# A change to a kernel

A Trainium2 kernel in raw Bass. Each change is traced through the code before it is run; then its result is given, and at the end why.

## The inputs

From the reference program:

~~~python
kernel_name = 'mk_cond_seq_d4_seqx_r4_bf9d7d'
~~~

The reference program's inputs, by name, type and shape:

~~~text
x: float32 [4, 512, 288]
cond_1152: float32 [4, 288]
L0_cond_w_adaln: float32 [288, 1728]
L0_cond_b_adaln: float32 [1728]
L0_cond_w_qkv: float32 [288, 864]
L0_cond_b_qkv: float32 [864]
L0_cond_w_proj: float32 [288, 288]
L0_cond_b_proj: float32 [288]
L0_cond_w_gate: float32 [288, 4]
L0_cond_w1: float32 [4, 288, 1152]
L0_cond_b1: float32 [4, 1152]
L0_cond_w2: float32 [4, 1152, 288]
L0_cond_b2: float32 [4, 288]
L1_cond_qkv_w: float32 [288, 864]
L1_cond_qkv_b: float32 [864]
L1_cond_out_w: float32 [288, 288]
L1_cond_out_b: float32 [288]
L1_cond_w1: float32 [288, 1152]
L1_cond_b1: float32 [1152]
L1_cond_w2: float32 [1152, 288]
L1_cond_b2: float32 [288]
L1_cond_ada_w: float32 [288, 1728]
L1_cond_ada_b: float32 [1728]
L2_cond_W_qkv: float32 [288, 864]
L2_cond_b_qkv: float32 [864]
L2_cond_W_proj: float32 [288, 288]
L2_cond_b_proj: float32 [288]
L2_cond_W_fc1: float32 [288, 1152]
L2_cond_b_fc1: float32 [1152]
L2_cond_W_fc2: float32 [1152, 288]
L2_cond_b_fc2: float32 [288]
L2_cond_W_ada: float32 [288, 1728]
L2_cond_b_ada: float32 [1728]
L3_cond_P: float32 [288, 64]
L3_cond_W: float32 [2016, 288]
L3_cond_b: float32 [2016]
~~~

## The kernel

This version passes the check below. Parts that the changes do not touch are left out, as marked.

~~~python
import concourse.bass as bass
from concourse import mybir
from contextlib import ExitStack
F32 = mybir.dt.float32
F32R = mybir.dt.float32r
BF16 = mybir.dt.bfloat16
I32 = mybir.dt.int32
ALU = mybir.AluOpType
ACT = mybir.ActivationFunctionType
AX = mybir.AxisListType
ADD = bass.bass_isa.ReduceOp.add
B, N, C = 4, 512, 288
TOK = B * N
HEADS, HD = 16, 18
HID = 4 * C
EXPERTS = 4
LAYERS = 3
P = 128
TT = N // P
NT = TOK // P
KC = C // P
TAIL = C - KC * P
T3 = 3 * TAIL
TB = T3 + 2
HG = HEADS // 4
QKC = 2 * C
QN = (QKC + P - 1) // P
HM = HID // P
STK = 6 * HD
MODW = 3 * C // 2
# ... lines 31 to 33 left out
UNITS = B * HM
# ... lines 35 to 41 left out
SQUARINGS = 16
RSQRT_SEED = float(0x5F3759DF - (1 << 30) - (1 << 22))
# ... lines 44 to 55 stand in the diff
FIRST = len(TAIL_STEPS) - O_STEPS
def build(nc, x, cond, layers, l3_P, l3_W, l3_b, out):
    ctx = ExitStack()
    with ctx:
        BASE = (nc.sbuf_base + 31) // 32 * 32
        top = [BASE]
        def at(name, shape, dt, offset):
            return nc.alloc_sbuf_tensor_at(name, shape, dt, offset=offset)
# ... lines 64 to 73 left out
        XR = new("residual", [P, NT, C], F32)
        xo = region(2 * KC * TOK * 4)
        XS = at("x_split", [P, B, 2, KC, N], F32R, xo)
        OT = at("o_t", [P, B * HG, N], F32, xo)
        XT = new("x_tail", [TB, TOK], F32R)
        ra = region(32768)
# ... lines 80 to 82 left out
        OH_ = at("o_hi", [P, KC, N], F32R, ra + 5632)
        FX = at("x_mod", [P, KC + 1, N], F32, ra + 16384)
        OL = at("o_lo", [P, KC, N], F32R, ra + 22528)
        OX = at("o_tail", [TB, N], F32R, ra + 26624)
        QR = at("qk_r", [P, 2, N], F32, ra + 28672)
# ... lines 88 to 102 left out
        GG = at("u_rot", [P, KC + 1, B * D3], F32, UT0 + 4352)
        rb = region(59392)
# ... lines 105 to 114 stand in the diff
        W2H = at("w2_hi", [P, HM, C], F32R, rb + 23040)
        W2L = at("w2_lo", [P, HM, C], F32R, rb + 33408)
        TA = at("attn_branch", [P, 2, C], F32, rb + 56064)
        HH = at("hid_hi", [P, 3, N], F32R, rb + 43776)
# ... lines 119 to 125 stand in the diff
        RAWP = RAWB[:, 0:3 * C].rearrange("p (k n) -> p k n", k=3)
        RAW2 = RAWB[:, :].rearrange("p (k n) -> p k n", k=HM)
        WPH = new("wproj_hi", [P, KC, C], F32R)
        WPL = new("wproj_lo", [P, KC, C], F32R)
        WPT = new("wproj_tail", [TB, C], F32R)
        GMSA = new("gate_msa", [P, B, C], F32)
# ... lines 132 to 138 stand in the diff
        RST = new("rstd", [P, NT], F32)
        RSH = new("minus_half_var", [P, TT], F32)
# ... lines 141 to 145 left out
        SC = new("silu_c", [97, 3, B], F32)
# ... lines 147 to 158 left out
        QX = new("qr_rows", [D3, 2, C], F32)
# ... lines 160 to 172 left out
        psum = ctx.enter_context(nc.psum_tensor("psum", [P, 8, 512], F32))
        def bk(i):
            return psum[:, i, :]
        QKD = [nc.dram_tensor(f"qk_parts_d{l}", [3, B, QKC, N], BF16, kind="Internal").ap() for l in range(LAYERS)]
        ONED = nc.dram_tensor("ones_d", [HG, 16, P], BF16, kind="Internal").ap()
        GD = [nc.dram_tensor(f"mods_d{l}", [6, B, C], F32, kind="Internal").ap() for l in range(LAYERS)]
        VD = nc.dram_tensor("skew_d", [B, SKEW], F32, kind="Internal").ap()
        SCD = nc.dram_tensor("silu_d", [B, C], F32, kind="Internal").ap()
        def sem(name):
            return ctx.enter_context(nc.semaphore(name))
        s_x = [sem(f"x_loaded{b}") for b in range(B)]
        s_in = sem("cond_loaded")
        s_ra = sem("raw_a_loaded")
        s_rb = sem("raw_b_loaded")
        s_wg = sem("wgate_loaded")
        s_cst = sem("constants_made")
# ... lines 189 to 195 stand in the diff
        s_gd = sem("gate_rows_stored")
        s_gm = sem("gate_msa_loaded")
        s_gl = sem("gate_mlp_loaded")
        s_mc_ = sem("mod_cols_made")
        s_wsp = sem("weight_hi_made")
# ... lines 201 to 204 left out
        s_fx = sem("x_modulated")
# ... lines 206 to 208 left out
        s_p1 = sem("qk_part0")
        s_r1 = sem("qk_rest")
        s_p2 = sem("qk_part1")
        s_p3 = sem("qk_part2")
        s_pd = [sem(f"qk_parts_stored{i}") for i in range(PARTS)]
        s_vm = sem("v_products")
        s_v = sem("v_copied")
        s_one = sem("ones_stored")
        s_or = sem("ones_row_loaded")
# ... lines 218 to 232 left out
        s_xr = sem("ffn_added")
# ... lines 234 to 243 left out
        s_ev = sem("ffn_copied")
# ... lines 245 to 263 left out
        s_fin = sem("last_added")
        s_out = sem("stored")
# ... lines 266 to 277 stand in the diff
            return 6 if u < UNITS - HM else 2
        def steps_beside(j):
# ... lines 280 to 293 left out
        def sets_of(l):
            return [f for f, (a, _) in enumerate(SETS) if a == l]
        def steps_of(l):
            return UNITS * len(sets_of(l))
        def split_pieces(l, j):
            f, u = first_set(l) + j // UNITS, j % UNITS
            pieces, more = [], f != sets_of(l)[-1]
            if more and u >= UNITS - HM:
                pieces.append(("1", f + 1, u - (UNITS - HM)))
            if more and u >= UNITS - HM + 3:
                pieces.append(("2", f + 1, u - (UNITS - HM + 3)))
            if f != first_set(l) and u < 3:
                pieces.append(("2", f, HM - 3 + u))
# ... lines 307 to 318 stand in the diff
        def loads(order):
            total, res = 0, {}
# ... lines 321 to 334 left out
        RA, RB = loads(order_a), loads(order_b)
        def split_terms(H, L, T, XHi, XLo, XTa, wc, xc, tail):
            terms = []
            for c in range(KC):
                terms += [(H[:, c, wc], XHi[:, c, xc]), (L[:, c, wc], XHi[:, c, xc]), (H[:, c, wc], XLo[:, c, xc])]
            return terms + [(T[0:tail, wc], XTa[0:tail, xc])]
        def ada(l):
            return [ADA0, ADA[1]] if l == 0 else ADA
        def gate_rows(g):
            return (slice(0, B), 4, slice(192 * g, 192 * g + C))
        QKV_CHUNKS = [(RAWQ[:, c, :], WQH[:, c, :]) for c in range(KC)] + [(RAWQ[0:TB, KC, :], WQT[:, :])]
        def qkv_cols(w, i, by_channel):
            cols = w[:, C * i:C * (i + 1)]
            if i == 2:
                return cols
            if by_channel:
                return cols.rearrange("p (g d h) -> p g d h", g=HG, h=4)
            return cols.rearrange("p (g h d) -> p g d h", g=HG, d=HD)
        block = ctx.enter_context(nc.Block())
        @block.sync
        def _(sp):
# ... lines 356 to 373 left out
            def load_w1(f):
                w1, b1, _, _ = ffn_weights(f)
                load_k288(RAW1, w1, b1, s_ra)
            def load_w2(f):
                _, _, w2, b2 = ffn_weights(f)
                sp.dma_start(RAW2, w2.rearrange("(k p) n -> p k n", p=P)).then_inc(s_rb, 16)
# ... lines 380 to 389 stand in the diff
                        dst = MODC[:, l, :, 2 * h:2 * h + 2, :].rearrange("p c v b -> p c (v b)")
                        for c in range(KC):
                            sp.dma_start(dst[:, c, :], src[:, :, P * c:P * c + P].rearrange("v b p -> p (v b)")).then_inc(s_ml, 16)
# ... lines 393 to 399 stand in the diff
                    sp.dma_start(SC[0:96, k, :], cond[:, 96 * k:96 * k + 96].rearrange("b p -> p b")).then_inc(s_in, 16)
            load_ada(0, 0)
            for b in range(B):
                sp.dma_start(XR[:, TT * b:TT * b + TT, :], x_v[b]).then_inc(s_x[b], 16)
                if b == 1:
                    sp.wait_ge(s_ra, RA["a", 0])
                    load_k288(RAWQ, layers[0]["qkv_w"], layers[0]["qkv_b"], s_ra)
# ... lines 407 to 416 left out
            with nc.allow_non_contiguous_dma("columns of the condition"):
                for k in range(3):
                    sp.dma_start(SCD[:, 96 * k:96 * k + 96].rearrange("b p -> p b"), SC[0:96, k, :]).then_inc(s_scd, 16)
            for l in range(LAYERS):
# ... lines 421 to 423 left out
                def load_stacks(bb, g):
                    for j, q, count in PART_RUNS:
                        place = slice(HD * j, HD * (j + count))
                        rows = [QKD[l][:, bass.ds(bb, 1), C * w + 4 * HD * g:C * w + 4 * HD * (g + 1), :].rearrange("a o (d h) t -> a (o d) (h t)", h=4) for w in range(2)]
                        sp.dma_start(Q6[place, g, :, :].rearrange("p h t -> p (h t)"), rows[0][q:q + 1].to_broadcast([count, HD, 4 * N]).rearrange("a d n -> d a n")).then_inc(s_ld[g], 16)
                        sp.dma_start(K6[place, g, :, :].rearrange("p h t -> p (h t)"), rows[1][0:count].rearrange("a d n -> d a n")).then_inc(s_ld[g], 16)
                def parts_stored(b):
                    for i in range(PARTS):
                        sp.wait_ge(s_pd[i], 16 * parts_in(l, b, i))
                ones = ONED.rearrange("g a p -> g (a p)").rearrange("(o g) (h n) -> o g h n", o=1, h=4)
                for b in range(B):
                    for m in range(QN):
# ... lines 436 to 454 stand in the diff
                        store_gates(0)
                def place_max(bb, g):
# ... lines 457 to 468 left out
                def ffn_loads():
                    if l + 1 < LAYERS:
                        store_gates(l + 1)
                        sp.wait_ge(s_mod, l + 2)
                    else:
                        sp.wait_ge(s_wl, split_no["p", l] + 1)
                    load_w1(f0)
# ... lines 476 to 482 stand in the diff
                        if not (last and g == 3):
                            place_max(bb + (g + 1) // 4, (g + 1) % 4)
                        if not (last and g >= 1) and not (g == 0 and beside):
                            sp.wait_ge(s_st, 256 * l + 16 * (4 * bb + g) + 1)
                            load_stacks(bb + (g + 3) // 4, (g + 3) % 4)
                        if g == 0 and beside:
                            beside()
# ... lines 490 to 495 left out
                for f in sets_of(l):
# ... lines 497 to 503 left out
                    if not last:
                        if f >= 1:
                            sp.wait_ge(s_ev, 16 * f)
# ... lines 507 to 509 left out
                    if f == f0 and l + 1 < LAYERS:
                        sp.wait_ge(s_xa, NT * (l + 1))
                        load_gate(l + 1, 0)
                    if f == V_SET - 1:
                        sp.wait_ge(s_lo, tn(0, 2, B - 1) + 1)
# ... lines 515 to 525 left out
                                sp.dma_start(UO[i:i + 1, :, i + 1:D3], VD[:, o:o + D3 - 1 - i].unsqueeze(0)).then_inc(s_uo, 16)
# ... lines 527 to 535 stand in the diff
                sp.dma_start(out_v[b], XR[:, TT * b:TT * b + TT, :]).then_inc(s_out, 16)
            sp.wait_ge(s_out, 16 * B)
        @block.gpsimd
        def _(gp):
# ... lines 540 to 560 left out
            def reflector(k):
                n, col = C - k, slice(k, k + 1)
                rows, pivot = QX[:, 0, k:C], QX[:, 1, 0:n]
# ... lines 564 to 615 left out
        def _(act):
            def mod_row(g):
                if g == 0:
                    act.wait_ge(s_m0, 2)
# ... lines 620 to 636 stand in the diff
                    act.activation(H[:, :, :], raw, ACT.Copy).then_inc(s_wsp, 1)
                else:
                    act.activation(H[:, :, :], raw[:, 0:KC, :], ACT.Copy)
                    act.activation(T[0:TB, :], raw[0:TB, KC, :], ACT.Copy).then_inc(s_wsp, 1)
            def split_hi_tile(kind, f, m):
                if kind == "1":
                    if m == 0:
                        act.wait_ge(s_ra, RA["1", f])
                    cols = slice(P * m, P * m + P)
                    act.activation(W1H[:, :, cols], RAW1[:, 0:KC, cols], ACT.Copy)
                    act.activation(W1T[0:TB, cols], RAW1[0:TB, KC, cols], ACT.Copy).then_inc(s_wsp, 1)
                else:
                    if m == 0:
                        act.wait_ge(s_rb, RB["2", f])
                    if m < HM - 1:
                        act.wait_ge(s_h2, (HM - 1) * (B * f - 1) + m + 1)
                    else:
                        act.wait_ge(s_f2, NT * f)
                    act.activation(W2H[:, m, :], RAW2[:, m, :], ACT.Copy).then_inc(s_wsp, 1)
            def turned(l, s, b, chunks=range(KC + 1)):
                n = tn(l, s, b)
                for c in chunks:
                    rows = P if c < KC else T3
                    act.wait_ge(s_tr, 3 * n + c + 1)
                    if n >= 1:
                        act.wait_ge(s_lo, n)
                    src = psum[0:rows, CHUNK_BANK[c], :]
                    if s == 1:
                        act.activation(FX[0:rows, c, :], src, ACT.Copy).then_inc(s_fx, 1)
                    else:
                        act.activation(FX[0:rows, c, :], src, ACT.Identity,
                                       bias=MODC[0:rows, l, c, s, b:b + 1], scale=MODC[0:rows, l, c, s + 1, b:b + 1]).then_inc(s_fx, 1)
                    act.wait_ge(s_fx, 3 * n + c + 1)
                    if s == 1:
                        if b >= 1:
                            act.wait_ge(s_pj, NT * l + TT * b)
                        dst = OH_[:, c, :] if c < KC else OX[0:T3, :]
                    else:
                        dst = XS[:, b, 0, c, :] if c < KC else XT[0:T3, N * b:N * b + N]
                    act.activation(dst, FX[0:rows, c, :], ACT.Copy).then_inc(s_hi, 1)
# ... lines 677 to 692 stand in the diff
                    qk_part1(i)
                    values(l, b, (0, 1))
                values(l, b, (2, 3))
            def values(l, b, tiles):
                for t in tiles:
                    i = NT * l + TT * b + t
                    act.wait_ge(s_vm, i + 1)
                    act.activation(V[:, TT * b + t, :], psum[:, 5 + i % 2, 0:C], ACT.Copy).then_inc(s_v, 1)
            def o_t(l, i):
                act.wait_ge(s_av, 64 * l + 4 * i + 4)
                act.activation(OT[:, bass.ds(i, 1), :].rearrange("p o n -> p (o n)"), bk(6), ACT.Copy).then_inc(s_ot, 1)
            def attention(l, bb, g, first=False):
                i = 4 * bb + g
                for v in range(16):
# ... lines 707 to 709 left out
                    if v == 8 and first:
                        for k in range(PARTS):
                            act.wait_ge(s_pd[k], 16 * parts_in(l, B - 1, k))
# ... lines 713 to 715 left out
            act.wait_ge(s_in, 48)
# ... lines 717 to 723 stand in the diff
                    mod_row(0)
                    qk_parts(l, 0)
                    turned(l, 0, 2)
                    mod_row(1)
                    qk_parts(l, 1)
                    turned(l, 0, 3)
                    act.wait_ge(s_wg, 64)
                    act.activation(WGH[:, :, :], WGR[:, 0:KC, :], ACT.Copy)
# ... lines 732 to 741 stand in the diff
                    mod_rows(l + 1)
# ... lines 743 to 748 left out
                f0, J = first_set(l), steps_of(l)
                act.wait_ge(s_ra, RA["1", f0])
# ... lines 751 to 753 left out
                for j in range(FIRST, J):
# ... lines 755 to 761 left out
                    if j == FIRST:
                        act.activation(W1T[0:TB, :], RAW1[0:TB, KC, :], ACT.Copy).then_inc(s_wsp, 1)
                    for b, k in steps_beside(j):
                        if k in (2, 8):
                            turned(l, 1 if k == 2 else 2, b, (0, 1))
                        if k in (3, 9):
                            turned(l, 1 if k == 3 else 2, b, (2,))
                    if j == -1:
                        act.activation(SCT[:, 0, :], SCT[:, 1, :], ACT.Gelu_apprx_tanh)
                        split_hi("2", f0, RAW2, W2H, None, s_rb, RB["2", f0])
                    for piece in split_pieces(l, j) if j >= 0 else ():
                        split_hi_tile(*piece)
                    if l == 0 and 0 <= j < UNITS and j % HM == 7:
# ... lines 775 to 780 stand in the diff
                        for b, first in enumerate(NEXT_UNIT):
                            if u == first + 2:
                                if b == 0:
                                    act.wait_ge(s_mc_, l + 3)
                                turned(l + 1, 0, b, (0, 1))
                            if u == first + 3:
                                turned(l + 1, 0, b, (2,))
            def last_x(b):
                for c in range(KC + 1):
                    rows = P if c < KC else TAIL
# ... lines 791 to 793 left out
                    act.activation(FX[0:rows, c, :], psum[0:rows, c, :], ACT.Copy).then_inc(s_zf, 1)
            last_x(0)
            for b in range(B):
# ... lines 797 to 799 left out
                act.activation(ZT[:, :], psum[0:D3, 3, :], ACT.Copy).then_inc(s_zc, 1)
# ... lines 801 to 803 left out
        def _(pe):
            def products(dst, terms, stop=True):
                for n, (a, r) in enumerate(terms):
                    i = pe.matmul(dst, a, r, start=(n == 0), stop=(n == len(terms) - 1))
                return i
# ... lines 809 to 812 left out
            def mod(n):
                if n == 0:
                    pe.wait_ge(s_ra, RA["a", 0])
                if n == MOD_HALF:
                    pe.wait_ge(s_rb, RB["a", 0])
                    pe.wait_ge(s_gr, 1)
                    pe.wait_ge(s_pt, 1)
                if n < 4 * (KC + 1):
                    v, c = divmod(n, KC + 1)
                    vec = (0, 1, 3, 4)[v]
                    rows = P if c < KC else TAIL
# ... lines 824 to 830 left out
                for k in range(3):
                    K = 97 if k == 0 else 96
                    w, c_ = ada(0)[vec // 3][0:K, k, cols], SC[0:K, k, :]
                    lhs, rhs = (w, c_) if n < 4 * (KC + 1) else (c_, w)
                    i = pe.matmul(psum[place], lhs, rhs, start=(k == 0), stop=(k == 2))
                if n in (MOD_HALF - 1, FIRST_MODS[-1]):
# ... lines 837 to 860 stand in the diff
                    rows = P if c < KC else T3
                    if c == 0:
                        pe.wait_ge(s_xn, n + 1)
                        if n >= 1:
                            pe.wait_ge(s_fx, 3 * n)
                    if c == 1 and l == 0 and s == 2 and b >= 1:
                        pe.wait_ge(s_lc, b)
                    if c == 2:
                        pe.wait_ge(s_fx, 3 * n + 1)
                    for t in range(TT):
                        i = pe.transpose(psum[0:rows, CHUNK_BANK[c], P * t:P * t + P], XN[n % 2][:, t, P * c:P * c + rows], IDN[:, :])
                    i.then_inc(s_tr, 1)
            def qkv(l, b, beside=None):
                pe.wait_ge(s_lo, tn(l, 0, b) + 1)
                for m in range(QN):
                    i = QN * (B * l + b) + m
                    if b == 0 and m == 0:
                        pe.wait_ge(s_wl, split_no["q", l, KC] + 1)
                    if b == 0 and m == KC:
                        pe.wait_ge(s_wl, split_no["q", l, 2 * KC + 1] + 1)
# ... lines 881 to 894 stand in the diff
                        pe.wait_ge(s_v, i - 1)
                    terms = split_terms(WQH, WQL, WQT, XS[:, b, 0], XS[:, b, 1], XT[:, N * b:N * b + N],
# ... lines 897 to 904 stand in the diff
                need = 128 * l + u
                if need > 0:
                    pe.wait_ge(s_mx, need)
                for j in range(2):
                    qt = 2 * (u % 2) + j
                    mm = pe.matmul(psum[:, 2 + j, :], Q6[0:STK, 0, u // 2, P * qt:P * qt + P], K6[0:STK, 0, u // 2, :], start=True, stop=True)
                mm.then_inc(s_s, 1)
# ... lines 912 to 1047 left out
            def u_step(n):
# ... lines 1049 to 1071 left out
                else:
                    for c in range(KC + 1):
                        rows = P if c < KC else TAIL
# ... lines 1075 to 1082 left out
            def turn_last(b):
                pe.wait_ge(s_xr, NT * (len(SETS) - 1) + TT * (b + 1))
                if b == 0:
                    pe.wait_ge(s_g, UNITS * len(SETS))
                    pe.wait_ge(s_pv, EXPM_STEPS + U_STEPS)
                for c in range(KC + 1):
                    rows = P if c < KC else TAIL
# ... lines 1090 to 1094 left out
            def change_last(b):
                pe.wait_ge(s_zc, b + 1)
                for t in range(TT):
                    if b == 0:
                        pe.wait_ge(s_ev, NT * len(SETS))
# ... lines 1100 to 1106 left out
            for l in range(LAYERS):
                if l == 0:
# ... lines 1109 to 1112 left out
                    turn(l, 0, 2)
                    for n in LAST_MODS:
                        mod(n)
                    qkv(l, 1)
                    turn(l, 0, 3)
# ... lines 1118 to 1131 stand in the diff
                attention(l, 0, 0, first=True)
                with pe.Fori(0, B - 1) as bb:
# ... lines 1134 to 1139 left out
                f0, J = first_set(l), steps_of(l)
# ... lines 1141 to 1164 left out
            for b in range(B):
                pe.wait_ge(s_zf, 3 * b + 3)
                for c in range(KC + 1):
                    rows = P if c < KC else TAIL
# ... lines 1169 to 1174 left out
        def _(dve):
# ... lines 1176 to 1180 left out
            def mods(vecs):
                early = 0 in vecs
# ... lines 1183 to 1195 left out
            def split_lo_qkv(l, w):
                for n, (raw, H) in enumerate(QKV_CHUNKS):
                    dve.wait_ge(s_wsp, split_no["q", l, (KC + 1) * w + n] + 1)
                    if n < KC:
                        L, rows = WQL[:, n, :], slice(0, P)
                    else:
                        L, rows = WQT[:, :], slice(2 * TAIL, T3 + 1)
                    dve.tensor_tensor(qkv_cols(L[rows], w, True), qkv_cols(raw[rows], w, False),
                                      qkv_cols(H[rows], w, True).bitcast(F32), ALU.subtract).then_inc(s_wl, 1)
# ... lines 1205 to 1212 left out
            def stats(b, l, s, tiles=range(TT)):
                for t in tiles:
                    i = dve.bn_stats(BN6[:, t, :], XR[:, TT * b + t, :])
                link(i)
                for t in tiles:
                    i = dve.bn_aggr(MV[:, TT * b + t, :], BN6[:, t, :])
                if tiles[-1] == TT - 1:
                    link(i)
                    rsqrt(slice(TT * b, TT * b + TT))
# ... lines 1222 to 1228 left out
            def normalise(l, s, b):
                n = tn(l, s, b)
                if s == 2 and b == 0:
                    dve.wait_ge(s_st, 256 * (l + 1))
                if n >= 2:
                    dve.wait_ge(s_tr, 3 * (n - 1))
                for t in range(TT):
                    i = dve.tensor_scalar(XN[n % 2][:, t, 0:C], XR[:, TT * b + t, :], MV[:, TT * b + t, 0:1], RST[:, TT * b + t:TT * b + t + 1],
                                          ALU.subtract, ALU.mult)
                link(i)
                tails(n)
# ... lines 1240 to 1243 left out
            def low(l, s, b):
                n = tn(l, s, b)
                dve.wait_ge(s_hi, 3 * n + 2)
                if s == 1:
                    H, L, T, cols = OH_[:, :, :], OL[:, :, :], OX, slice(0, N)
                    if b == 0:
                        dve.memset(OX[T3:TB, :].bitcast(F32), 1.0)
                    if b >= 1:
                        dve.wait_ge(s_pj, NT * l + TT * b)
                else:
                    H, L, T, cols = XS[:, b, 0], XS[:, b, 1], XT, slice(N * b, N * b + N)
                dve.tensor_tensor(L, FX[:, 0:KC, :], H.bitcast(F32), ALU.subtract)
                dve.wait_ge(s_hi, 3 * n + 3)
                dve.tensor_tensor(T[TAIL:2 * TAIL, cols], FX[TAIL:2 * TAIL, KC, :], T[TAIL:2 * TAIL, cols].bitcast(F32), ALU.subtract).then_inc(s_lo, 1)
# ... lines 1258 to 1282 stand in the diff
                dve.wait_ge(s_s, 128 * l + 8 * i + u + 1)
                o = 2 * (u % 2) if bank is None else bank
                dve.tensor_reduce(MX[:, g % 2, 2 * u:2 * u + 2], psum[:, o:o + 2, :], AX.X, ALU.max, negate=True).then_inc(s_mx, 1)
# ... lines 1286 to 1301 left out
            def o_rows(l, b, tiles):
# ... lines 1303 to 1315 left out
                if tiles[-1] == TT - 1:
                    dve.wait_ge(s_on, NT * l + TT * b + TT)
                    tails(n)
            def turned_o(l, chunks):
                n = tn(l, 1, 0)
                for c in chunks:
                    rows = P if c < KC else T3
# ... lines 1323 to 1329 left out
            def attn_add(l, b, tiles):
# ... lines 1331 to 1337 left out
                rows = XR[:, TT * b + tiles[0]:TT * b + tiles[-1] + 1, :]
# ... lines 1339 to 1358 left out
            def gate_ranks(b):
# ... lines 1360 to 1372 left out
                dve.tensor_tensor(lg, lg, cmp.unsqueeze(2).to_broadcast([P, TT, EXPERTS]), ALU.subtract).then_inc(s_cw, 1)
# ... lines 1374 to 1380 left out
            def split_lo_tile(kind, f, m):
                dve.wait_ge(s_wsp, split_done(kind, f, m))
                if kind == "2":
                    dve.tensor_tensor(W2L[:, m, :], RAW2[:, m, :], W2H[:, m, :].bitcast(F32), ALU.subtract).then_inc(s_wl, 1)
# ... lines 1385 to 1387 left out
                dve.tensor_tensor(W1T[2 * TAIL:T3 + 1, cols], RAW1[2 * TAIL:T3 + 1, KC, cols], W1T[2 * TAIL:T3 + 1, cols].bitcast(F32), ALU.subtract).then_inc(s_wl, 1)
            def hidden_parts(f, u):
# ... lines 1390 to 1401 left out
                dve.tensor_tensor(HL[:, m % 3, :], HF[:, i % 2, :], HH[:, m % 3, :].bitcast(F32), ALU.subtract).then_inc(s_h, 1)
            def ffn_take(f, b):
                grp = B * f + b
                l = SETS[f][0]
# ... lines 1406 to 1412 stand in the diff
            def ffn_add(f, b):
                l, e = SETS[f]
                if b == 0 and e == 0:
                    dve.wait_ge(s_gl, 16 * (l + 1))
                dve.wait_ge(s_ev, TT * (B * f + b + 1))
                for t in range(TT):
                    w = CW[:, TT * b + t, e:e + 1] if l == 0 else 1.0
                    i = dve.scalar_tensor_tensor(T1[:, t, :], T1[:, t, :], w, GMLP[:, b, :], ALU.mult, ALU.mult)
                link(i)
                dve.tensor_tensor(XR[:, TT * b:TT * b + TT, :], XR[:, TT * b:TT * b + TT, :], T1[:, :, :], ALU.add).then_inc(s_xr, TT)
                dve.wait_ge(s_xr, NT * f + TT * (b + 1))
                if f == sets_of(l)[-1] and l + 1 < LAYERS and b < B - 1:
                    stats(b, l + 1, 0)
# ... lines 1426 to 1511 left out
            dve.memset(XT[T3:TB, :].bitcast(F32), 1.0).then_inc(s_cst, 1)
# ... lines 1513 to 1525 left out
            for l in range(LAYERS):
                if l == 0:
                    split_lo_qkv(l, 0)
                    low(l, 0, 0)
                    split_lo_qkv(l, 1)
# ... lines 1531 to 1537 stand in the diff
                    low(l, 0, 2)
                    mods((2, 3))
                    normalise(l, 0, 3)
                    qkv(l, 1)
                    low(l, 0, 3)
                    dve.wait_ge(s_ce, 1)
                    dve.tensor_tensor(WGL[:, :, :], WGR[:, 0:KC, :], WGH[:, :, :].bitcast(F32), ALU.subtract)
                    dve.tensor_tensor(WGT[2 * TAIL:T3, :], WGR[2 * TAIL:T3, KC, :], WGT[2 * TAIL:T3, :].bitcast(F32), ALU.subtract).then_inc(s_wl2, 1)
# ... lines 1546 to 1558 stand in the diff
                dve.wait_ge(s_v, NT * (l + 1))
                stage(l, 0, 0)
                for u in range(8):
                    row_max(l, 0, 1, u)
# ... lines 1563 to 1565 left out
                f0, J = first_set(l), steps_of(l)
                for j in range(FIRST, J):
# ... lines 1568 to 1588 left out
                    if j == HM // 2 and l + 1 < LAYERS:
                        mod_cols(l + 1)
                    if l == 0 and 0 <= j < UNITS and j % HM == 5:
# ... lines 1592 to 1597 stand in the diff
                        for b, first in enumerate(NEXT_UNIT):
                            if u == first:
                                normalise(l + 1, 0, b)
                            if u == first + 3:
                                low(l + 1, 0, b)
# ... lines 1603 to 1641 left out
~~~

## The check

Each version is built for the chip and then run in the instruction-level simulator with its race detector on. The run must end, and the outputs must be finite and agree with the reference within bounds. A version can fail by a data race, a semaphore race, a deadlock, NaN or inf, wrong values, a read of memory that it has not written, or a refusal by the build. The simulator fills memory that was never written with NaN and refuses most reads of bytes that still belong to an earlier tile.

## Change 1, to the kernel above

~~~diff
--- before.py
+++ after.py
@@ -44,12 +44,12 @@
 RSQRT_STEPS = 3
 TINY = 1e-37
 CHUNK_BANK = (2, 3, 2)
-QK_BANK = (0, 1, 7)
 V_SET, EXPM_SET, U_SET = 1, 2, 5
 EXPM_UNIT, U_UNIT = 15, UNITS - HM
 PARTS = 5
 O_STEPS = 11
 NEXT_UNIT = (25, 27, 32)
+QKV_UNIT = (30, 32, 33)
 TAIL_STEPS = {(2, 2): 0, (2, 5): 1, (3, 0): 2, (3, 2): 3, (3, 4): 4, (3, 6): 5}
 P_UNIT = 31
 W1_UNIT = 8 - O_STEPS
@@ -105,10 +105,10 @@
         PE_ = at("probs", [P, TT, 4, N], F32, rb)
         VST = at("v_stage", [P, HG, TT, 4, 32], F32, rb + 32768)
         V = at("v", [P, NT, C], F32, rb + 40960)
-        WQH = at("wqkv_hi", [P, KC, 3 * C], F32R, rb)
-        WQL = at("wqkv_lo", [P, KC, 3 * C], F32R, rb + 6912)
-        WQT = at("wqkv_tail", [TB, 3 * C], F32R, rb + 13824)
-        PT = at("qk_parts", [P, PARTS, 3, N], BF16, rb + 17408)
+        WQH = at("wqkv_hi", [P, KC, HID], F32R, rb)
+        WQL = at("wqkv_lo", [P, KC, HID], F32R, rb + 9216)
+        WQT = at("wqkv_tail", [TB, HID], F32R, rb + 18432)
+        PT = [at("qk_parts", [P, 3, 3, N], BF16, rb + 23040), at("qk_parts_more", [P, 2, 3, N], BF16, ra + 22528)]
         W1H = at("w1_hi", [P, KC, HID], F32R, rb)
         W1L = at("w1_lo", [P, KC, HID], F32R, rb + 9216)
         W1T = at("w1_tail", [TB, HID], F32R, rb + 18432)
@@ -119,7 +119,7 @@
         HL = at("hid_lo", [P, 3, N], F32R, rb + 49920)
         RAWA = new("raw_a", [P, 3 * HID], F32)
         RAWB = new("raw_b", [P, HM * C], F32)
-        ADA0 = at("ada0", [P, 3, 3 * C], F32, rb + 17408)
+        ADA0 = at("ada0", [P, 3, 3 * C], F32, rb + 23040)
         ADA = [RAWA[:, 0:9 * C].rearrange("p (k n) -> p k n", k=3), RAWB[:, :].rearrange("p (k n) -> p k n", k=3)]
         RAWQ = RAWA[:, 0:9 * C].rearrange("p (k n) -> p k n", k=3)
         RAW1 = RAWA[:, :].rearrange("p (k n) -> p k n", k=3)
@@ -132,7 +132,8 @@
         GMLP = new("gate_mlp", [P, B, C], F32)
         B2B = new("b2_rows", [P, 2, C], F32)
         T1 = new("branch", [P, TT, C], F32)
-        GROW = at("mod_rows", [B, 6, C], F32, top[0] - TT * C * 4 - 2 * C * 4)
+        GROW = at("mod_rows", [P, MODW], F32, top[0] - TT * C * 4)
+        GATES = at("gate_rows", [B, 2, C], F32, top[0] - TT * C * 4 + MODW * 4)
         MODC = new("mod_cols", [P, LAYERS, KC + 1, 4, B], F32)
         MV = new("ln_stats", [P, NT, 2], F32)
         BN6 = new("bn6", [P, TT, 6], F32)
@@ -189,7 +190,6 @@
         s_sce = sem("exp_of_minus_c")
         s_sc = sem("silu_made")
         s_m0 = sem("first_mod_products")
-        s_mp = sem("mod_row_products")
         s_ml = sem("mod_cols_loaded")
         s_mod = sem("mod_products")
         s_gr = sem("gate_rows_copied")
@@ -266,12 +266,22 @@
         LOAD = 16 * 2 * len(PART_RUNS)
         def tn(l, s, b):
             return 12 * l + (b if s == 0 else 3 + s + 2 * b)
-        def qk_bank(b, m):
-            return QK_BANK[(QN * b + m) % 3]
+        def qk_bank(l, b, m):
+            return (0, 1, 3 if l >= 1 and b == 0 else 7)[(QN * b + m) % 3]
         def chunk(m):
             return min(P, QKC - P * m)
+        def part_slot(i):
+            b, m = i // QN % B, i % QN
+            return m % 3 if b == B - 1 else m
+        def part(i):
+            k = part_slot(i)
+            return PT[k // 3][0:chunk(i % QN), k % 3]
+        def parts_before(i, k):
+            return sum(part_slot(n) == k for n in range(i))
         def parts_in(l, b, k):
-            return (QN * (B * l + b + 1) - k + PARTS - 1) // PARTS
+            return parts_before(QN * (B * l + b + 1), k)
+        def mods_stored(l):
+            return 16 * (1 + 8 * l)
         def rows_copied(l):
             return 2 + 4 * l
         def add_unit(u):
@@ -307,12 +317,14 @@
             return pieces
         events = []
         for l in range(LAYERS):
-            events += [("q", l, i) for i in range(3 * (KC + 1))] + ([("p", l)] if l == 0 else [])
+            if l == 0:
+                events += [("q", l, i) for i in range(3 * (KC + 1))] + [("p", l)]
             events += [("1", first_set(l)), ("2", first_set(l))]
             for j in range(steps_of(l)):
                 events += split_pieces(l, j)
             if l + 1 < LAYERS:
-                events.append(("p", l + 1))
+                events += [("q", l + 1, i) for i in range(KC + 1)] + [("p", l + 1)]
+                events += [("q", l + 1, i) for i in range(KC + 1, 3 * (KC + 1))]
         split_no = {k: i for i, k in enumerate(events)}
         def split_done(kind, f, m):
             return split_no[(kind, f, m) if (kind, f, m) in split_no else (kind, f)] + 1
@@ -380,10 +392,15 @@
                 sp.dma_start(B2B[:, f % 2, :], b2.partition_broadcast(P)).then_inc(s_b2[f % 2], 16)
             def store_gates(l):
                 sp.wait_ge(s_gr, rows_copied(l))
-                vecs = slice(2, 6, 3) if l == 0 else slice(0, 6)
-                sp.dma_start(GD[l][vecs].rearrange("v b c -> b v c"), GROW[:, vecs, :]).then_inc(s_gd, 16)
+                if l == 0:
+                    sp.dma_start(GD[l][2:6:3].rearrange("v b c -> b v c"), GATES[:, :, :]).then_inc(s_gd, 16)
+                    return
+                for n in range(4):
+                    v, a = divmod(MODW * n, C)
+                    sp.dma_start(GD[l][v, :, a:C], GROW[32 * n:32 * n + B, 0:C - a]).then_inc(s_gd, 16)
+                    sp.dma_start(GD[l][v + 1, :, 0:MODW - C + a], GROW[32 * n:32 * n + B, C - a:MODW]).then_inc(s_gd, 16)
             def load_mods(l):
-                sp.wait_ge(s_gd, 16 * (l + 1))
+                sp.wait_ge(s_gd, mods_stored(l))
                 with nc.allow_non_contiguous_dma("columns of the modulation"):
                     for h in range(2):
                         src = GD[l][3 * h:3 * h + 2]
@@ -393,7 +410,7 @@
                         for r in range(3):
                             sp.dma_start(dst[r * TAIL:(r + 1) * TAIL, KC, :], src[:, :, KC * P:C].rearrange("v b p -> p (v b)")).then_inc(s_ml, 16)
             def load_gate(l, g):
-                sp.wait_ge(s_gd, 16 * (l + 1))
+                sp.wait_ge(s_gd, mods_stored(l))
                 sp.dma_start((GMSA, GMLP)[g][:, :, :], GD[l][2 + 3 * g].partition_broadcast(P)).then_inc((s_gm, s_gl)[g], 16)
             with nc.allow_non_contiguous_dma("columns of the condition"):
                 for k in range(3):
@@ -436,19 +453,24 @@
                         i = QN * (B * l + b) + m
                         sp.wait_ge(s_p3, i + 1)
                         sp.dma_start(QKD[l][:, b, P * m:P * m + chunk(m), :].rearrange("a p t -> p a t"),
-                                     PT[0:chunk(m), i % PARTS, :, :]).then_inc(s_pd[i % PARTS], 16)
-                        if (b, m) == (2, 2):
+                                     part(i)).then_inc(s_pd[part_slot(i)], 16)
+                        if (b, m) == (2, 0):
                             sp.wait_ge(s_one, 16)
                             sp.wait_ge(s_tr, 3 * tn(l, 1, 0))
                             sp.wait_ge(s_lo, tn(l, 1, 0))
                             parts_stored(0)
                             load_stacks(0, 0)
+                        if (b, m) == (3, 0):
+                            parts_stored(2)
                             sp.dma_start(K6[STK:STK + 1, 0:3, :, :], ones[:, 0:3]).then_inc(s_or, 16)
                         if (b, m) in ((3, 0), (3, 2)):
                             load_stacks(0, 1 + m // 2)
                     if l == 0 and b == 2:
                         sp.wait_ge(s_wl, split_no["p", 0] + 1)
                         load_ada(1, 1)
+                    if l >= 1 and b == 0:
+                        sp.wait_ge(s_xr, NT * (sets_of(l - 1)[-1] + 1))
+                        load_gate(l, 1)
                     if l == 0 and b == 0:
                         sp.wait_ge(s_mod, 1)
                         load_k288(RAWP, layers[0]["out_w"], layers[0]["out_b"], s_rb)
@@ -476,7 +498,7 @@
                     if f0 >= 2:
                         sp.wait_ge(s_ev, 16 * (f0 - 1))
                     if l + 1 < LAYERS:
-                        sp.wait_ge(s_gd, 16 * (l + 2))
+                        sp.wait_ge(s_gd, mods_stored(l + 1))
                     load_w2(f0)
                 def attention_loads(bb, last, beside=None):
                     for g in range(HG):
@@ -527,9 +549,6 @@
                 if l + 2 < LAYERS:
                     sp.wait_ge(s_wl, split_no["p", l + 1] + 1)
                     load_ada(l + 2, 1)
-                if l + 1 < LAYERS:
-                    sp.wait_ge(s_xr, NT * (sets_of(l)[-1] + 1))
-                    load_gate(l + 1, 1)
             out_v = out.rearrange("b (t p) c -> b p t c", p=P)
             for b in range(B):
                 sp.wait_ge(s_fin, TT * (b + 1))
@@ -620,17 +639,17 @@
                 else:
                     act.wait_ge(s_mod, 1)
                     act.wait_ge(s_mc_, 2)
-                act.activation(GROW[:, 2 + 3 * g, :], psum[gate_rows(g)], ACT.Copy).then_inc(s_gr, 1)
+                act.activation(GATES[:, g, :], psum[gate_rows(g)], ACT.Copy).then_inc(s_gr, 1)
             def mod_rows(l):
-                rows = GROW[:, :, :].rearrange("b v c -> b (v c)")
+                act.wait_ge(s_mod, l + 1)
                 for n in range(4):
-                    act.wait_ge(s_mp, 4 * (l - 1) + n + 1)
-                    act.activation(rows[:, MODW * n:MODW * n + MODW], psum[0:B, 4 + n, 0:MODW], ACT.Copy).then_inc(s_gr, 1)
-            def split_hi_qkv(l):
-                act.wait_ge(s_ra, RA["q", l])
-                for w in range(3):
-                    for raw, H in QKV_CHUNKS:
-                        act.activation(qkv_cols(H, w, True), qkv_cols(raw, w, False), ACT.Copy).then_inc(s_wsp, 1)
+                    rows = slice(32 * n, 32 * n + B)
+                    act.activation(GROW[rows, :], psum[rows, 4, 0:MODW], ACT.Copy).then_inc(s_gr, 1)
+            def split_hi_qkv(l, w):
+                if w == 0:
+                    act.wait_ge(s_ra, RA["q", l])
+                for raw, H in QKV_CHUNKS:
+                    act.activation(qkv_cols(H, w, True), qkv_cols(raw, w, False), ACT.Copy).then_inc(s_wsp, 1)
             def split_hi(kind, n, raw, H, T, s, value):
                 act.wait_ge(s, value)
                 if T is None:
@@ -677,16 +696,19 @@
             def qk_part1(i):
                 act.wait_ge(s_r1, i + 1)
                 r = slice(0, chunk(i % QN))
-                act.activation(PT[r, i % PARTS, 1, :], QR[r, i % 2, :], ACT.Copy).then_inc(s_p2, 1)
+                act.activation(part(i)[:, 1, :], QR[r, i % 2, :], ACT.Copy).then_inc(s_p2, 1)
             def qk_parts(l, b):
                 for m in range(QN):
                     i = QN * (B * l + b) + m
+                    if l >= 1 and b == 2 and m <= KC:
+                        turned(l, 0, 3, (m,))
                     if m == QN - 1 and b < B - 1:
                         values(l, b, (0, 1))
                     act.wait_ge(s_qk, i + 1)
-                    if i >= PARTS:
-                        act.wait_ge(s_pd[i % PARTS], 16 * (i // PARTS))
-                    act.activation(PT[0:chunk(m), i % PARTS, 0, :], psum[0:chunk(m), qk_bank(b, m), :], ACT.Copy).then_inc(s_p1, 1)
+                    k = part_slot(i)
+                    if parts_before(i, k) >= 1:
+                        act.wait_ge(s_pd[k], 16 * parts_before(i, k))
+                    act.activation(part(i)[:, 0, :], psum[0:chunk(m), qk_bank(l, b, m), :], ACT.Copy).then_inc(s_p1, 1)
                     if b >= 1 or m >= 1:
                         qk_part1(i - 1)
                 if b == B - 1:
@@ -717,7 +739,8 @@
             act.activation(SCT[:, 0, :], SC[0:96, :, :].rearrange("p k b -> p (k b)"), ACT.Exp, scale=-1.0).then_inc(s_sce, 1)
             for l in range(LAYERS):
                 if l == 0:
-                    split_hi_qkv(l)
+                    for w in range(3):
+                        split_hi_qkv(l, w)
                     act.wait_ge(s_mc_, 1)
                     turned(l, 0, 0)
                     turned(l, 0, 1)
@@ -732,10 +755,8 @@
                     act.activation(WGT[:, :], WGR[0:T3, KC, :], ACT.Copy).then_inc(s_ce, 1)
                     split_hi("p", l, RAWP, WPH, WPT, s_rb, RB["p", l])
                 else:
-                    split_hi_qkv(l)
                     qk_parts(l, 0)
                     qk_parts(l, 1)
-                    turned(l, 0, 3)
                 qk_parts(l, 2)
                 qk_parts(l, 3)
                 if l + 1 < LAYERS:
@@ -775,6 +796,8 @@
                         act.wait_ge(s_cw, j // HM + 1)
                         tiles = slice(TT * (j // HM), TT * (j // HM + 1))
                         act.activation(CW[:, tiles, :], LG[:, tiles, :], ACT.Exp).then_inc(s_ce, 1)
+                    if l + 1 < LAYERS and j >= J - UNITS and u in QKV_UNIT:
+                        split_hi_qkv(l + 1, QKV_UNIT.index(u))
                     if l + 1 < LAYERS and j == J - UNITS + P_UNIT:
                         split_hi("p", l + 1, RAWP, WPH, WPT, s_rb, RB["p", l + 1])
                     if l + 1 < LAYERS and j >= J - UNITS:
@@ -837,24 +860,18 @@
                     i.then_inc(s_m0, 1)
                 if n == MOD_PRODUCTS - 1:
                     i.then_inc(s_mod, 1)
-            def mod_rows(l, u):
-                if u == 0:
-                    pe.wait_ge(s_v, NT * l)
-                    pe.wait_ge(s_ra, RA["a", l])
-                    pe.wait_ge(s_rb, RB["a", l])
-                    if l == 1:
-                        pe.wait_ge(s_gr, 2)
-                        pe.wait_ge(s_mc_, 2)
-                for j in range(12 * u // 8, 12 * (u + 1) // 8):
-                    n, k = divmod(j, 3)
+            def mod_rows(l):
+                pe.wait_ge(s_ra, RA["a", l])
+                pe.wait_ge(s_rb, RB["a", l])
+                if l == 1:
+                    pe.wait_ge(s_gr, 2)
+                    pe.wait_ge(s_mc_, 2)
+                for k in range(3):
                     K = 97 if k == 0 else 96
-                    w = ada(l)[n // 2][0:K, k, MODW * (n % 2):MODW * (n % 2) + MODW]
-                    i = pe.matmul(psum[0:B, 4 + n, 0:MODW], SC[0:K, k, :], w, start=(k == 0), stop=(k == 2))
-                    if k == 2:
-                        i.then_inc(s_mp, 1)
-                if u == 7:
-                    pe.wait_ge(s_mp, 4 * l)
-                    pe.sem_inc(s_mod, 1)
+                    for n in range(4):
+                        w = ada(l)[n // 2][0:K, k, MODW * (n % 2):MODW * (n % 2) + MODW]
+                        i = pe.matmul(psum[32 * n:32 * n + B, 4, 0:MODW], SC[0:K, k, :], w, start=(k == 0), stop=(k == 2))
+                i.then_inc(s_mod, 1)
             def turn(l, s, b, chunks=range(KC + 1)):
                 n = tn(l, s, b)
                 for c in chunks:
@@ -881,14 +898,16 @@
                     if i >= 3:
                         pe.wait_ge(s_r1, i - 2)
                     if l >= 1 and b == 0 and m == 2:
-                        pe.wait_ge(s_ev, NT * (sets_of(l - 1)[-1] + 1))
+                        pe.wait_ge(s_fx, 3 * tn(l, 0, 2) + 2)
                     cols = slice(P * m, P * m + chunk(m))
-                    products(psum[0:chunk(m), qk_bank(b, m), :], split_terms(WQH, WQL, WQT, XS[:, b, 0], XS[:, b, 1], XT[:, N * b:N * b + N],
+                    products(psum[0:chunk(m), qk_bank(l, b, m), :], split_terms(WQH, WQL, WQT, XS[:, b, 0], XS[:, b, 1], XT[:, N * b:N * b + N],
                                                                              cols, slice(0, N), TB)).then_inc(s_qk, 1)
-                    if beside and m >= 1:
-                        beside(m - 1)
+                    if beside:
+                        beside(m)
                 if b == 0:
                     pe.wait_ge(s_wl, split_no["q", l, 3 * (KC + 1) - 1] + 1)
+                    if l >= 1:
+                        pe.wait_ge(s_ev, NT * (sets_of(l - 1)[-1] + 1))
                 for t in range(TT):
                     i = NT * l + TT * b + t
                     if i >= 2:
@@ -897,8 +916,10 @@
                                         slice(2 * C, 3 * C), slice(P * t, P * t + P), TB)
                     products(psum[:, 5 + i % 2, 0:C], [(r, a) for a, r in terms]).then_inc(s_vm, 1)
                     if beside:
-                        beside(QN - 1 + t)
+                        beside(QN + t)
             def early_scores(l, u):
+                if u < 0:
+                    return
                 if u == 0:
                     pe.wait_ge(s_fx, 3 * tn(l, 1, 0))
                     pe.wait_ge(s_ld[0], LOAD * (B * l + 1))
@@ -1118,14 +1139,14 @@
                 else:
                     qkv(l, 0)
                     qkv(l, 1)
-                    turn(l, 0, 3)
-                qkv(l, 2)
-                qkv(l, 3, lambda u: early_scores(l, u))
+                    turn(l, 0, 3, (0, 1))
+                qkv(l, 2, lambda n: turn(l, 0, 3, (2,)) if l >= 1 and n == 0 else None)
+                qkv(l, 3, lambda n: early_scores(l, n - 1))
                 pe.wait_ge(s_r1, QN * B * (l + 1))
                 for u in range(8):
                     scores(l, 0, 1, u)
-                    if l + 1 < LAYERS:
-                        mod_rows(l + 1, u)
+                    if l + 1 < LAYERS and u == 1:
+                        mod_rows(l + 1)
                 pe.wait_ge(s_v, NT * (l + 1))
                 if l + 1 < LAYERS:
                     pe.wait_ge(s_gr, rows_copied(l + 1))
@@ -1258,25 +1279,27 @@
             def qk_part2(i):
                 dve.wait_ge(s_p2, i + 1)
                 r = slice(0, chunk(i % QN))
-                dve.tensor_tensor(PT[r, i % PARTS, 2, :], QR[r, i % 2, :], PT[r, i % PARTS, 1, :], ALU.subtract).then_inc(s_p3, 1)
+                dve.tensor_tensor(part(i)[:, 2, :], QR[r, i % 2, :], part(i)[:, 1, :], ALU.subtract).then_inc(s_p3, 1)
             def qkv(l, b, beside=None, early=False):
                 for m in range(QN):
                     i = QN * (B * l + b) + m
-                    if beside and m == KC:
-                        beside()
+                    if beside:
+                        beside(m)
+                    if early and m >= 2:
+                        row_max(l, 0, 0, m - 2, 2)
                     dve.wait_ge(s_p1, i + 1)
                     if i >= 2:
                         dve.wait_ge(s_p3, i - 1)
                     r = slice(0, chunk(m))
-                    dve.tensor_tensor(QR[r, i % 2, :], psum[r, qk_bank(b, m), :], PT[r, i % PARTS, 0, :], ALU.subtract).then_inc(s_r1, 1)
+                    dve.tensor_tensor(QR[r, i % 2, :], psum[r, qk_bank(l, b, m), :], part(i)[:, 0, :], ALU.subtract).then_inc(s_r1, 1)
                     if b >= 1 or m >= 1:
                         qk_part2(i - 1)
-                    if early and m >= 2:
-                        row_max(l, 0, 0, m - 2, 2)
+                if early:
+                    row_max(l, 0, 0, QN - 2, 2)
                 if b == B - 1:
                     qk_part2(i)
                 if early:
-                    for u in range(QN - 2, 8):
+                    for u in range(QN - 1, 8):
                         row_max(l, 0, 0, u, 2)
             def row_max(l, bb, g, u, bank=None):
                 i = 4 * bb + g
@@ -1406,7 +1429,7 @@
                 if b == 0:
                     dve.wait_ge(s_b2[f % 2], 16 * (f // 2 + 1))
                     if f == first_set(l) and l + 1 < LAYERS:
-                        dve.wait_ge(s_gd, 16 * (l + 2))
+                        dve.wait_ge(s_gd, mods_stored(l + 1))
                 for t in range(TT):
                     dve.wait_ge(s_f2, TT * grp + t + 1)
                     dve.tensor_tensor(T1[:, t, :], psum[:, 4 + t, 0:C], B2B[:, f % 2, :], ALU.add).then_inc(s_ev, 1)
@@ -1531,7 +1554,7 @@
                     split_lo_qkv(l, 2)
                     first_stats(2)
                     low(l, 0, 1)
-                    qkv(l, 0, lambda: normalise(l, 0, 2))
+                    qkv(l, 0, lambda m: normalise(l, 0, 2) if m == KC else None)
                     dve.wait_ge(s_pq, 1)
                     dve.tensor_copy(QX[:, 0, :], psum[0:D3, 4, 0:C]).then_inc(s_pt, 1)
                     first_stats(3)
@@ -1546,13 +1569,15 @@
                     split_lo(("p", l), RAWP, WPH, WPL, WPT)
                     qkv(l, 2)
                 else:
-                    for w in range(3):
-                        split_lo_qkv(l, w)
+                    def last_batch(m):
+                        if m == 1:
+                            ffn_add(sets_of(l - 1)[-1], B - 1)
+                        if m == 3:
+                            stats(B - 1, l, 0)
                     ffn_take(sets_of(l - 1)[-1], B - 1)
-                    ffn_add(sets_of(l - 1)[-1], B - 1)
-                    qkv(l, 0, lambda: stats(B - 1, l, 0))
-                    qkv(l, 1, lambda: normalise(l, 0, B - 1))
-                    qkv(l, 2, lambda: low(l, 0, B - 1))
+                    qkv(l, 0, last_batch)
+                    qkv(l, 1, lambda m: normalise(l, 0, B - 1) if m == 0 else None)
+                    qkv(l, 2, lambda m: low(l, 0, B - 1) if m == 2 else None)
                 link(dve.memset(VST[:, :, :, :, HD:32], 0.0))
                 link(dve.memset(VST[:, :, :, :, HD:HD + 1], 1.0))
                 qkv(l, 3, early=True)
@@ -1592,6 +1617,8 @@
                         gate_ranks(j // HM)
                     if l == 0 and 0 <= j < UNITS and j % HM == 8:
                         gate_weights(j // HM)
+                    if l + 1 < LAYERS and j >= J - UNITS and u - 1 in QKV_UNIT:
+                        split_lo_qkv(l + 1, QKV_UNIT.index(u - 1))
                     if l + 1 < LAYERS and j == J - UNITS + P_UNIT:
                         split_lo(("p", l + 1), RAWP, WPH, WPL, WPT)
                     if l + 1 < LAYERS and j >= J - UNITS:
~~~

### Trace

1. Hunks in order.
- Constants: QK_BANK goes and QKV_UNIT = (30, 32, 33) arrives.
- rb layout: WQH/WQL/WQT take HID columns, so they share W1H/W1L/W1T's layout. PT splits into slots 0-2 (rb+23040) and slots 3-4 (ra+22528). ADA0 moves to rb+23040.
- GROW becomes [P, 432] over T1, with GATES behind it.
- s_mp goes. qk_bank takes l, and part_slot, parts_before and mods_stored are new.
- Event order: next layer's q 0-2, then p, then q 3-8.
- SP: eight gate stores; the ones load and GMLP load move.
- ACT: mod_rows reads four quadrants of bank 4. The qkv split moves into the last set. turned(l,0,3) moves into qk_parts(l,2).
- PE: mod_rows is one burst, and the bank 7 wait moves.
- DVE: ffn_add, stats, normalise and row_max move.

2. Sizes: KC=2, TAIL=32, T3=96, TB=98, QN=5, HM=9, UNITS=36, MODW=432. WQT ends at 18432+4608 = 23040. PT[0] is 3·3·512·2 = 9216 bytes, ending at 32256, below VST at 32768. PT[1] is 6144 bytes, ra+22528 to ra+28672, where QR begins. It covers OL (4096) and OX (2048) exactly, and starts where FX ends. GROW 1728 + GATES 2304 = 4032, within T1's 4608. No overrun.

3. Does the early split overwrite W1 columns still needed? w=0 is columns 0-287, tiles 0-2, last read by units 27-29. w=1 is 288-575, tiles 2-4, units 29-31. w=2 is 576-863, tiles 4-6, units 31-33. ACT splits at u=30, 32, 33. The existing `pieces.append(("1", f + 1, u - (UNITS - HM)))` overwrites tile m at step 27+m with only a raw-load wait for m=0, so ACT at step u already follows unit u's first product. Unit 33 at u=33 is the tight case and meets that. Units 34 and 35 read columns from 896. DVE follows at 31, 33, 34 through s_wsp. The exact ACT wait is on an omitted line, but the tile split depends on the same one.

4. Do event numbers match the increments? ACT: u=30 gives q0-2, u=31 p, u=32 q3-5, u=33 q6-8. DVE at u=31 runs `split_lo_qkv` above `split_lo(("p"...`, then w=1 at 33 and w=2 at 34. Both match the list. Layer 0 keeps nine q, then p. PE's waits use indices 2, 5 and 8 by name. These agree.

5. PT slots. Batches 0-2 use slots 0..4; batch 3 uses 0,1,2,0,1. At (3,3), ACT waits s_pd[0] for every earlier store, including (3,0). That store needs s_p3 from DVE's qk_part2 at (3,1), so no cycle. parts_in uses the same count. parts_stored(2) runs after store (3,0) has been issued: could that store's increments satisfy it early? ACT waited for the previous slot 0 stores before writing (3,0), so the threshold was already met.

6. Slots 3-4 lie in ra, which the stacks also use (their addresses are omitted). `load_stacks(0, 0)` is at (2,0), while slots 3-4 of batch 2 are live. Groups 1 and 2 and the ones row come after `parts_stored(2)`. Four groups of 4096 bytes for each of Q6 and K6 fill the 32768-byte region; in either order group 0 lies in 0-4096 and 16384-20480, away from 22528. OL/OX are rewritten after ACT's attention wait on all s_pd.

7. Is PT[0] safe against W2H? ACT writes slot 0 only after s_qk of the first product, issued behind every FFN matmul; the Trainium skill says matmuls complete in program order. ADA0 overlaps PT and VST by address, but its readers precede that same product, as when old slots 0-3 covered it.

8. Layer 1 banks. b=0 uses 0,1,3,0,1. Bank 3 at m=2 waits `s_fx, 3 * tn(l, 0, 2) + 2`, meaning chunks 0 and 1 of that turn have been read. Values in banks 5/6 wait s_ev, which also protects bank 7 at (1,0) and bank 4 later. DVE reads bank 3 for (0,2); qkv(1) waits s_r1 beyond it before turn(l,0,3) writes bank 3.

9. Deadlock in layer 1? DVE does ffn_take, then (0,0), ffn_add at m=1 and stats at m=3. Normalise opens qkv 1, and PE turns chunks 0,1 after qkv 1. ACT takes chunk 0 at m=0 and chunk 1 at m=1; PE turns chunk 2 after (2,0), with `s_fx, 3 * n + 1` met; ACT takes it at m=2; DVE low is at m=2 before waiting for p1. SP sits at (2,0) for s_tr and s_lo, and no batch 2 slot needs a batch 2 store. Its s_xr wait after batch 0 is met at m=1. This resolves.

10. Early scores: m=1..4 give u=0..3, and 5+t-1 gives 4..7. DVE takes row_max 0,1,2 at m=2,3,4, then 3, then 4-7. PE u=1 needs s_mx one, given at DVE m=2, which needs only u=0 from PE m=1. PE's m=4 needs r1 of (3,1). No cycle; all eight maxima are taken once.

11. mod_rows writes psum[32n:32n+4, 4, 0:432], k outer. Four groups are open in one bank: does start erase a neighbour? The Trainium skill's PSUM page limits the clear to bank × written quadrants, and these are four different quadrants. Start partitions 0/32/64/96 are legal column tiles. The removed s_v wait guarded banks 5/6, now unused; bank 4 has s_gr and s_mc_ for layer 0, s_ev later. The last matmul raises s_mod, in order.

12. Stores: n=0 gives vector 0 whole and vector 1 columns 0-143; n=1 gives vector 1 from 144 and vector 2 whole; n=2,3 repeat for 3-5. Counts are 1 + 8l, so 16, 144, 272. T1's first write in the layer waits mods_stored(l+1). GROW is rewritten after layer l-1's final ffn_add, because ACT has since waited on later DVE s_r1.

13. GMLP reload waits s_xr of the last batch, so it cannot overtake ffn_add.

14. No fault is found. The riskiest new access is w=2 written over W1 tiles 4-6 at u=33, closed by ACT's step order that the W1 tile split also rests on. Omitted SP load lines keep a little doubt. The forecast is a pass.

Verdict before the run: it passes the check (chance of passing: 85 in 100).

### Result

The version passed the check. It also gave the right result on a Trainium2 chip.

## Why change 1 passed

A near version failed with a data race:

~~~text
RaceCondition: Single-core race (core 0)
WRITE(k_stack_54) without proper synchronization with prior op READ(qk_parts_more_84) which is DVE instruction #176, but this WRITE is only synchronized with DVE instructions through #173. The current op is SDMA packets on HWDGE queue of SP (qSPDynamicHW) engines 0 (#52 on engine 0).
Prior Instruction I-17939 : DVE TensorTensor wait:S[qk_part2]>=12 out=[dt.float32@qk_r_61_set+512:[[1024, 128], [1, 512]]] in=[dt.float32@psum_set+512:[[4096, 128], [1, 512]], dt.bfloat16@qk_parts_more_84_set:[[3072, 128], [1, 512]]] op=AluOpType.subtract  update:S[qk_rest]++1
[cut]
~~~

From that version to this one:

~~~diff
--- before.py
+++ after.py
@@ -461,7 +461,7 @@
                             parts_stored(0)
                             load_stacks(0, 0)
-                            sp.dma_start(K6[STK:STK + 1, 0:3, :, :], ones[:, 0:3]).then_inc(s_or, 16)
                         if (b, m) == (3, 0):
                             parts_stored(2)
+                            sp.dma_start(K6[STK:STK + 1, 0:3, :, :], ones[:, 0:3]).then_inc(s_or, 16)
                         if (b, m) in ((3, 0), (3, 2)):
                             load_stacks(0, 1 + m // 2)
~~~

The risk is the new home of slots 3 and 4: `at("qk_parts_more", [P, 2, 3, N], BF16, ra + 22528)`. It shares memory with K6, as the near run's message shows (`k_stack` against `qk_parts_more`), although K6's own allocation is left out.

The near version issued the write to `K6[STK:STK + 1, 0:3, :, :]` at (2, 0), beside `load_stacks(0, 0)`. The ones row spans groups 0 to 2, not group 0 alone. The read it raced is DVE #176, which waits `S[qk_part2]>=12`. Since `dve.wait_ge(s_p3, i - 1)` gives 12 at i = 13, this is batch 2, m = 3: the residual subtraction reading part 0 of slot 3. The DMA was ordered only through DVE #173.

The passing version issues that DMA at (3, 0), after `parts_stored(2)`. That call waits for the completed stores of batches 0 to 2 in all five slots. Store (2, 3) itself waits `s_p3` at least 14, so DVE's read is over. Batch 3 uses slots 0 to 2 only, through `m % 3 if b == B - 1`, so nothing writes slots 3 and 4 again in that layer before groups 1 and 2 and the ones row land.

The rule comes from the message: a write over shared bytes must be ordered after the last read under the other name.

The trace in hindsight. The forecast was right. Step 6 decided it: it put the ones row and groups 1 and 2 behind `parts_stored(2)`, the order whose absence raced in the near version. Step 5 supports it with the slot count for batch 3. 

Step 6 inferred K6's place from sizes; the message confirms that K6 and `qk_parts_more` share bytes. Step 14 called the w=2 split the riskiest access, resting with step 3 on left-out ACT and PE lines. The passing run reports no race there, and the right result on the chip agrees. Step 7's order of the ADA0 readers and step 6's order for OL and OX also rest on left-out lines.

To carry over. When a buffer moves into memory that DMA loads will fill, check each of those DMAs by the whole range it writes, a one-row store over several groups included, and find the completion wait that puts it after the last read under the old name.
